# A change to a kernel

A Trainium2 kernel in raw Bass. Each change is traced through the code before it is run; then its result is given, and at the end why.

## The inputs

The reference program's inputs, by name, type and shape:

~~~text
x: float32 [4, 256, 256]
ctx_512: float32 [4, 256, 64]
L0_attn_Wq: float32 [256, 256]
L0_attn_Wk: float32 [256, 256]
L0_attn_Wv: float32 [256, 256]
L0_attn_Wo: float32 [256, 256]
L0_attn_rms_w: float32 [256]
L0_xattn_W_k: float32 [64, 64]
L0_xattn_b_k: float32 [64]
L0_xattn_ln_gamma: float32 [256]
L0_xattn_ln_beta: float32 [256]
L0_ffn_Wr: float32 [256, 8]
L0_ffn_We: float32 [8, 256, 256]
L0_ffn_be: float32 [8, 256]
~~~

## The kernel

This version passes the check below. Parts that the changes do not touch are left out, as marked.

~~~python
from contextlib import ExitStack
import numpy as np
import concourse.bass as bass
from concourse import mybir
F32 = mybir.dt.float32
F32R = mybir.dt.float32r
U32 = mybir.dt.uint32
ALU = mybir.AluOpType
ACT = mybir.ActivationFunctionType
AX_X = mybir.AxisListType.X
P = 128
B, T, D = 4, 256, 256
TILES = T // P
KC = D // P
H, DH = 16, 16
GROUPS = H * DH // P
# ... lines 17 to 19 left out
DC = 64
E, TOP = 8, 2
UNITS = TILES * E // 2
# ... lines 23 to 29 stand in the diff
C_KDEC = C_SIN + TILES * 2 * ROT
C_QDEC = C_KDEC + H
# ... lines 32 to 34 left out
C_ALL = C_IOTA + E
# ... lines 36 to 59 left out
class Count:
# ... lines 61 to 64 left out
    def tick(self):
        self.n += 1
        return 1
    def now(self):
        return self.i * self.each + self.n
def decoder_layer(nc, x, ctx, wq, wk, wv, wo, rms_w, w_k, b_k, ln_gamma, ln_beta, wr, we, be,
                  consts, decay, out):
    with ExitStack() as stack:
        def sb(name, shape, dt=F32):
            return stack.enter_context(nc.sbuf_tensor(name, shape, dt))
        def sem(name):
            return stack.enter_context(nc.semaphore(name))
# ... lines 77 to 82 left out
        w_ctx = sb("w_ctx", [DC, DC])
        w_ctxT = sb("w_ctxT", [DC, TILES * DC])
# ... lines 85 to 90 stand in the diff
        w_e_s = [sb(f"w_e_{n}", [P, KC, E * D], F32R) for n in ("hi", "lo")]
        b_e = sb("b_e", [P, D])
# ... lines 93 to 96 left out
        ident = cst[:, C_IDENT:C_IDENT + P]
        xin = sb("xin", [P, TILES, D])
        xres = sb("xres", [P, TILES, D])
# ... lines 100 to 111 stand in the diff
        rot_b = sb("rot_b", [P, TILES, 2 * H, 2, ROT])
        vpad = sb("vpad", [P, TILES, H, 2 * DH])
# ... lines 114 to 121 left out
        rms_ve = sb("rms_ve", [P, TILES])
        rms_rs = sb("rms_rs", [P, TILES])
# ... lines 124 to 134 stand in the diff
        rsum = sb("rsum", [P, TILES])
        x2 = sb("x2", [P, TILES, D])
        h3T = [sb(f"h3T_{n}", [P, KC, T], F32R) for n in ("hi", "lo")]
        lg = sb("lg", [P, TILES, E])
# ... lines 139 to 141 left out
        onehot = sb("onehot", [P, TOP, TILES, E])
        gdiff = sb("gdiff", [P, TILES])
        gexp = sb("gexp", [P, TILES])
        gden = sb("gden", [P, TILES])
# ... lines 146 to 151 stand in the diff
        acc = sb("acc", [P, TILES, D])
        outb = sb("outb", [P, TILES, D])
        bank = [stack.enter_context(nc.psum_tensor(f"bank{n}", [P, 512], F32)) for n in range(6)]
        ebank = [stack.enter_context(nc.psum_tensor(f"ebank{n}", [P, 512], F32)) for n in range(2)]
        def is_last(b):
            return isinstance(b, int) and b == B - 1
        def biases_after(b):
            return 8 if isinstance(b, int) and b >= B - 2 else 12
# ... lines 160 to 166 stand in the diff
        s_wqkv = [sem(f"{n}_loaded") for n in ("wq", "wk", "wv")]
        s_we = [sem(f"we{k}_loaded") for k in range(KC)]
        s_const = sem("pool_consts_ready")
        s_hi, s_lo = sem("weights_high_parts"), sem("weights_low_parts")
        s_be_hi, s_be_lo = sem("biases_high_parts"), sem("biases_low_part")
        s_wqkv_hi, s_wqkv_lo = sem("wqkv_high_parts"), sem("wqkv_low_parts")
# ... lines 173 to 181 stand in the diff
        s_xres = sem("residual_copied")
        s_qkv_ps, s_qk, s_v = sem("qkv_in_psum"), sem("qk_on_sbuf"), sem("v_on_sbuf")
        s_rb, s_rot, s_kd = sem("rotary_cross_terms"), sem("rotated"), sem("k_decayed")
        s_qkT_ps, s_qkT, s_qd = sem("qkT_in_psum"), sem("qkT_on_sbuf"), sem("q_decayed")
        s_st_ps, s_st = sem("state_in_psum"), sem("state_masked")
        s_sc_ps, s_sc = sem("scores_in_psum"), sem("scores_decayed")
        s_at_ps, s_at = sem("attention_in_psum"), sem("attention_on_sbuf")
        s_ss, s_y = sem("square_sums"), sem("attention_projected")
        s_rms_var, s_rms_rstd, s_x1 = sem("rms_variance"), sem("rms_rstd"), sem("x1_ready")
# ... lines 191 to 198 stand in the diff
                                         sem("expert_bias_in_psum"), sem("expert_bias_on_sbuf"), sem("biases_added"))
# ... lines 200 to 209 stand in the diff
        @block.sync
        def _(sp):
            def load_x(i):
                sp.dma_start(xin[:], x[i].rearrange("(t p) d -> p t d", p=P)).then_inc(s_x, 16)
            load_x(0)
            for n, w in enumerate((wq, wk, wv)):
                sp.dma_start(w_qkv[:, :, n * D:(n + 1) * D], w.rearrange("(c p) n -> p c n", p=P)).then_inc(s_wqkv[n], 16)
            for t in range(TILES):
                sp.dma_start(b_ctx[t * DC:(t + 1) * DC], b_k.rearrange("(p a) -> p a", a=1)).then_inc(s_bx, 16)
            sp.dma_start(dec[:], decay.rearrange("p (h n) -> p h n", h=H)).then_inc(s_dec, 16)
            sp.dma_start(w_o[:], wo.rearrange("(c p) n -> p c n", p=P)).then_inc(s_wo, 16)
            for c in range(KC):
                sp.dma_start(rms_col[:, c:c + 1], rms_w[c * P:(c + 1) * P].rearrange("(p a) -> p a", a=1)).then_inc(s_wo, 16)
            for c in range(KC):
                sp.dma_start(w_e[:, c].rearrange("p (e f) -> p e f", e=E),
                             we.rearrange("e (c p) f -> p c e f", p=P)[:, c]).then_inc(s_we[c], 16)
            sp.dma_start(gam[:], ln_gamma.partition_broadcast(P)).then_inc(s_gb, 16)
            sp.dma_start(bet[:], ln_beta.partition_broadcast(P)).then_inc(s_gb, 16)
            sp.dma_start(w_r[:], wr.rearrange("(c p) e -> p c e", p=P)).then_inc(s_wr, 16)
            sp.wait_ge(s_const, 5)
            for k in range(3):
# ... lines 231 to 237 stand in the diff
                    sp.dma_start(cin[:], ctx[i].rearrange("(t p) d -> p t d", p=P)).then_inc(s_ctx, 16)
                if experts:
                    b = i - 2
# ... lines 241 to 247 stand in the diff
        def _(pool):
            nc.gpsimd.memset(nhalf[:], -0.5).then_inc(s_const, 1)
# ... lines 250 to 253 left out
            pool.wait_ge(s_const, 5)
            def rsqrt(dst, src, i, ready, done, each=1):
# ... lines 256 to 270 stand in the diff
                    v = qk[:, t, :].rearrange("p (h a r) -> p h a r", a=2, r=DH // 2)
                    for a in range(2):
                        at = C_SIN + (t * 2 + a) * ROT
                        sin = cst[:, at:at + ROT].unsqueeze(1).to_broadcast([P, 2 * H, ROT])
                        nc.gpsimd.tensor_tensor(rot_b[:, t, :, a, :], v[:, :, 1 - a, 0:ROT], sin,
                                                ALU.mult).then_inc(s_rb, 1)
                if front:
                    pool.wait_ge(s_rot, TILES * i + 1)
                    kdec = cst[:, C_KDEC:C_KDEC + H].unsqueeze(2).to_broadcast([P, H, DH])
                    nc.gpsimd.tensor_tensor(kd[:].rearrange("p (h d) -> p h d", h=H),
                                            qk[:, 0, D:].rearrange("p (h d) -> p h d", h=H), kdec,
                                            ALU.mult).then_inc(s_kd, 1)
                if back:
                    rsqrt(rs[2], ve[2], i - 1, s_var[2], s_rstd[2])
                if front and not back:
                    pool.wait_ge(s_hi, 2)
                    nc.gpsimd.tensor_tensor(w_e_s[1][:, 0], w_e[:, 0], w_e_s[0][:, 0].bitcast(F32),
# ... lines 288 to 294 stand in the diff
            act.wait_ge(s_const, 1)
            act.activation(act_warm[:], nhalf[:], ACT.Exp)
            act.dma_start(cin[:], ctx[0].rearrange("(t p) d -> p t d", p=P)).then_inc(s_ctx, 16)
# ... lines 298 to 300 left out
            def body(i, front, back, experts):
                j = i - 1
                ln3_banks = ebank if front else bank[2:4]
                pkv_bank, sim_banks = (bank[2], bank[3:5]) if front else (bank[0], (bank[4], bank[1]))
                def high_weights(n):
                    act.wait_ge(s_wqkv[n], 16)
                    act.copy(w_qkv_s[0][:, :, n * D:(n + 1) * D], w_qkv[:, :, n * D:(n + 1) * D]).then_inc(s_wqkv_hi, 1)
                def transposed(n, b, banks, dst):
                    for t in range(TILES):
                        act.wait_ge(s_nT_ps[n], TILES * b + t + 1)
                        act.copy(dst[:, :, t * P:(t + 1) * P],
                                 banks[t][:, 0:D].rearrange("p (c n) -> p c n", c=KC)).then_inc(s_nT[n], 1)
                def queries_keys(t):
                    act.wait_ge(s_qkv_ps, TILES * i + t + 1)
                    act.copy(qk[:, t, :], bank[t][:]).then_inc(s_qk, 1)
                def values(t):
                    vp = vpad[:, t].rearrange("p (k a) n -> p k (a n)", a=2)
                    for a in range(2):
# ... lines 319 to 330 stand in the diff
                    act.copy(kT[:, t], bank[t][:, D:].rearrange("p (g n) -> p g n", g=GROUPS))
                    for k in range(4):
                        o = act.activation(qx[:, t, :, k, :], bank[t][:, 0:D].rearrange("p (g n) -> p g n", g=GROUPS),
                                           ACT.Copy, scale=cst[:, C_PICK + k:C_PICK + k + 1])
                    o.then_inc(s_qkT, 1)
                def attention_out(t):
                    act.wait_ge(s_at_ps, TILES * i + t + 1)
                    src = bank[t][:, 0:D].rearrange("p (g n) -> p g n", g=GROUPS)
                    act.activation(sqT[:, t], src, ACT.Square)
# ... lines 340 to 345 stand in the diff
                    transposed(0, i, bank[0:2], h1T[0])
                if front and not back:
                    high_weights(1)
                    high_weights(2)
                    act.wait_ge(s_wctxT_ps, 1)
# ... lines 351 to 358 stand in the diff
                    act.wait_ge(s_x, 16 * (i + 1))
# ... lines 360 to 376 stand in the diff
                    queries_keys(1)
                    head_queries(0)
                if back:
                    softmax_exp(1)
                if front:
                    values(1)
                    act.wait_ge(s_c_ps, 3 * i + 3)
                    act.copy(kv[:], bank[5][:, 0:TILES * DC].rearrange("p (t d) -> p t d", t=TILES)).then_inc(s_c, 1)
                    head_queries(1)
                if front and not back:
                    act.wait_ge(s_be, 48)
                    act.copy(b_e_s[:], b_e[:]).then_inc(s_be_hi, 1)
                    act.wait_ge(s_wr, 16)
                    act.copy(w_r_s[:, :, 0, :], w_r[:]).then_inc(s_hi, 1)
# ... lines 391 to 403 stand in the diff
                    act.wait_ge(s_gT_ps, i)
                    act.copy(gateT[:], bank[0][:, 0:T]).then_inc(s_gT, 1)
# ... lines 406 to 430 stand in the diff
                    cols = slice(t * P, (t + 1) * P)
                    nc.vector.tensor_tensor(dst[1][:, :, cols], banks[t][:, 0:D].rearrange("p (c n) -> p c n", c=KC),
                                            dst[0][:, :, cols].bitcast(F32), ALU.subtract).then_inc(s_nT_lo[n], 1)
            def add_units(b, q):
                for n in range(4 * q, 4 * q + 4):
# ... lines 436 to 438 left out
                    if n == 0:
                        dve.wait_ge(s_gate, b + 1)
                    if n == biases_after(b):
                        dve.wait_ge(s_acc, b + 1)
                    last = e == E - 1
                    if last and not (isinstance(b, int) and b == 0):
                        dve.wait_ge(s_st0 if t == 0 else s_st1, 16 * b)
                    if e:
                        dve.wait_ge(s_exd, TILES * E * b + n - 1)
# ... lines 448 to 454 stand in the diff
                ln3_banks = ebank if front else bank[2:4]
                pkv_bank, sim_banks = (bank[2], bank[3:5]) if front else (bank[0], (bank[4], bank[1]))
                vf.begin(i)
                vb.begin(j)
                def low_weights(n):
                    dve.wait_ge(s_wqkv_hi, n + 1)
                    nc.vector.tensor_tensor(w_qkv_s[1][:, :, n * D:(n + 1) * D], w_qkv[:, :, n * D:(n + 1) * D],
                                            w_qkv_s[0][:, :, n * D:(n + 1) * D].bitcast(F32),
                                            ALU.subtract).then_inc(s_wqkv_lo, 1)
                def rotate(t):
                    dve.wait_ge(s_qk, TILES * i + t + 1)
                    rows = qk[:, t, :].rearrange("p (h r) -> p h r", r=DH // 2)[:, :, 0:ROT]
                    cos = cst[:, C_COS + t * ROT:C_COS + (t + 1) * ROT].unsqueeze(1).to_broadcast([P, 4 * H, ROT])
                    ra = rot_a[:, t].rearrange("p h a r -> p (h a) r")
                    rb = rot_b[:, t].rearrange("p h a r -> p (h a) r")
                    nc.vector.tensor_tensor(ra, rows, cos, ALU.mult).then_inc(v_front, vf.tick())
                    dve.wait_ge(v_front, vf.now())
# ... lines 472 to 492 stand in the diff
                        nc.vector.tensor_tensor(probs[:, t, 4 * n:4 * n + 4, :],
                                                bank[2 + n][:].rearrange("p (h n) -> p h n", h=4),
                                                dec[:, 4 * n:4 * n + 4, :], ALU.mult).then_inc(s_sc, 1)
                def route():
                    dve.wait_ge(s_lg, i)
                    lgp = ln3_banks[0][:, 0:TILES * 2 * E].rearrange("p (t n e) -> p t e n", n=2, e=E)
                    nc.vector.tensor_reduce(lg[:], lgp, AX_X, ALU.add).then_inc(s_lg_read, 1)
                    dve.drain()
                    for t in range(TILES):
                        nc.vector.max(top[:, t, :], lg[:, t, :]).then_inc(v_back, vb.tick())
                    dve.wait_ge(v_back, vb.now())
                    nc.vector.tensor_tensor(gdiff[:], top[:, :, 1], top[:, :, 0], ALU.subtract).then_inc(s_gd, 1)
                    for t in range(TILES):
                        nc.vector.max_index(idx[:, t, :], top[:, t, :], lg[:, t, :]).then_inc(v_back, vb.tick())
                    dve.wait_ge(v_back, vb.now())
                    nc.vector.tensor_copy(idxf[:], idx[:, :, 0:TOP]).then_inc(v_back, vb.tick())
                    dve.wait_ge(v_back, vb.now())
                    iota = cst[:, C_IOTA:C_IOTA + E].unsqueeze(1).to_broadcast([P, TILES, E])
                    for k in range(TOP):
                        nc.vector.tensor_tensor(onehot[:, k], iota, idxf[:, :, k:k + 1].to_broadcast([P, TILES, E]),
                                                ALU.is_equal)
                    dve.wait_ge(s_ge, i)
                    nc.vector.tensor_scalar(gden[:], gexp[:], 1.0, None, ALU.add).then_inc(v_back, vb.tick())
                    dve.wait_ge(v_back, vb.now())
                    nc.vector.reciprocal(gw[:, 0, :], gden[:]).then_inc(v_back, vb.tick())
                    dve.wait_ge(v_back, vb.now())
                    nc.vector.tensor_tensor(gw[:, 1, :], gexp[:], gw[:, 0, :], ALU.mult).then_inc(v_back, vb.tick())
                    dve.wait_ge(v_back, vb.now())
                    for k in range(TOP):
                        nc.vector.tensor_tensor(gpart[:, k], onehot[:, k],
# ... lines 523 to 530 stand in the diff
                    nc.vector.tensor_tensor(gate_s[:, :, 32:32 + E], gate[:], gate_s[:, :, 0:E].bitcast(F32),
                                            ALU.subtract).then_inc(s_gate_s, 1)
                def late(steady=None, last=None):
                    q = steady if front else last
                    if experts and q is not None:
                        add_units(i - 2, q)
                if not front and not back:
                    for q in range(E // 2):
                        add_units(i - 2, q)
# ... lines 540 to 556 stand in the diff
                    low_parts(0, i, bank[0:2], h1T)
                if front and not back:
                    low_weights(1)
                    low_weights(2)
# ... lines 561 to 573 stand in the diff
                if back:
                    softmax_input(1)
                    residual2(0)
                if front:
                    rotate(1)
# ... lines 579 to 588 stand in the diff
                        dve.wait_ge(s_dec, 16)
                    decay_scores(0)
# ... lines 591 to 593 left out
                    nc.vector.tensor_tensor(qd[:], bank[1][:, 0:D].rearrange("p (g n) -> p g n", g=GROUPS),
                                            cst[:, C_QDEC:C_QDEC + D].rearrange("p (g n) -> p g n", g=GROUPS),
                                            ALU.mult).then_inc(s_qd, 1)
                if back:
                    low_parts(2, j, ln3_banks, h3T)
                if front:
                    dve.wait_ge(s_st_ps, i + 1)
                    nc.vector.tensor_tensor(state[:], bank[0][:, 0:D].rearrange("p (g n) -> p g n", g=GROUPS),
                                            cst[:, C_BLOCK:C_BLOCK + P].unsqueeze(1).to_broadcast([P, GROUPS, P]),
                                            ALU.mult).then_inc(s_st, 1)
# ... lines 604 to 612 left out
                if front and not back:
# ... lines 614 to 617 left out
                    for c in range(KC):
                        nc.vector.tensor_scalar(w_o[:, c, :], w_o[:, c, :], rms_col[:, c:c + 1], None,
                                                ALU.mult).then_inc(s_wo_scaled, 1)
                    dve.wait_ge(s_gb, 32)
                if front:
                    for t in range(TILES):
                        dve.wait_ge(s_ss, TILES * i + t + 1)
                        nc.vector.tensor_scalar(rms_ve[:, t:t + 1], bank[4 + t][:, 0:1], 1.0 / D, RMS_EPS,
                                                ALU.mult, ALU.add).then_inc(s_rms_var, 1)
                    dve.wait_ge(s_rms_rstd, i + 1)
                    dve.wait_ge(s_xres, i + 1)
                    for t in range(TILES):
                        dve.wait_ge(s_y, TILES * i + t + 1)
                        nc.vector.scalar_tensor_tensor(out=x1[:, t, :], in0=bank[2 + t][:, 0:D],
# ... lines 632 to 638 stand in the diff
            def split_product(dst, a, b, a_cols, b_cols):
                parts = [(0, 0), (1, 0), (0, 1)]
                for n, (ka, kb) in enumerate(parts):
                    for c in range(KC):
                        mm = pe.matmul(dst, a[ka][:, c, a_cols], b[kb][:, c, b_cols],
                                       start=(n == 0 and c == 0), stop=(n == 2 and c == KC - 1))
                return mm
            def keep_clock(n, dst):
# ... lines 647 to 656 stand in the diff
                ln3_banks = ebank if front else bank[2:4]
                pkv_bank, sim_banks = (bank[2], bank[3:5]) if front else (bank[0], (bank[4], bank[1]))
                first = isinstance(i, int) and i == 0
                def expert_unit(b, u):
                    q, t = divmod(u, TILES)
                    if is_last(b):
                        if u < 2:
                            pe.wait_ge(s_exd, TILES * E * (b - 1) + 8 + 3 + t)
                        elif u == 2:
                            pe.wait_ge(s_lg_read, b + 1)
                        elif u >= EARLY:
# ... lines 668 to 679 stand in the diff
                    pe.wait_ge(s_nT_lo[0], TILES * i + t + 1)
                    cols = slice(t * P, (t + 1) * P)
# ... lines 682 to 684 left out
                    if t == 0:
                        pe.wait_ge(s_c, 3 * i + 1)
                    elif back:
                        pe.wait_ge(s_z, TILES * i)
# ... lines 689 to 700 left out
                def state_product():
                    pe.wait_ge(s_kd, i + 1)
                    for g in range(GROUPS):
                        vg = vpad[:, 0].rearrange("p (k a) n -> p k (a n)", a=2)[:, g * PAIRS:(g + 1) * PAIRS]
                        vg = vg.rearrange("p k (u n) -> p k u n", n=DH)[:, :, 0:4:3, :]
                        mm = pe.matmul(bank[0][:, g * P:(g + 1) * P], kd[:, g * P:(g + 1) * P], vg,
                                       start=True, stop=True)
                    mm.then_inc(s_st_ps, 1)
                def attend(t):
# ... lines 710 to 713 left out
                    for g in range(GROUPS):
                        for par in range(2):
                            for q in range(PAIRS):
# ... lines 717 to 719 left out
                                mm = pe.matmul(bank[t][32 * q:32 * q + 32, g * P:(g + 1) * P], vpad[:, t, h, :],
                                               probs[:, t, h, :],
                                               start=(par == 0), stop=(par == 1 and t == 0))
                        if t == 1:
                            for q in range(PAIRS):
                                mm = pe.matmul(bank[t][32 * q:32 * q + 32, g * P:(g + 1) * P],
                                               state[:, g, 32 * q:32 * q + 32], qd[:, g, :], start=False, stop=True)
                    mm.then_inc(s_at_ps, 1)
                def project(t):
                    pe.wait_ge(s_at, TILES * i + t + 1)
                    for g in range(GROUPS):
                        mm = pe.matmul(bank[4 + t][:, 0:1], sqT[:, t, g, :], onescol[:],
                                       start=(g == 0), stop=(g == GROUPS - 1))
                    mm.then_inc(s_ss, 1)
                    for g in range(GROUPS):
                        mm = pe.matmul(bank[2 + t][:, 0:D], attT[:, t, g, :], w_o[:, g, :],
                                       start=(g == 0), stop=(g == GROUPS - 1))
                    mm.then_inc(s_y, 1)
                def late(steady=(), last=()):
                    for u in (steady if front else last) if experts else ():
                        if back or u >= EARLY:
# ... lines 741 to 758 stand in the diff
                        for t in range(TILES):
# ... lines 760 to 767 stand in the diff
                if first:
# ... lines 769 to 776 stand in the diff
                        mm = pe.matmul(sim_banks[t][:, 0:T], pkvT[half, :], kvT[half, :], start=True, stop=True)
# ... lines 778 to 784 stand in the diff
                if front:
                    if first:
                        pe.wait_ge(s_wqkv_lo, 2)
                    qkv(0)
# ... lines 789 to 795 stand in the diff
                        pe.wait_ge(s_rot, TILES * i + t + 1)
                        for b in range(2 * GROUPS):
                            mm = pe.transpose(bank[t][:, b * P:(b + 1) * P], qk[:, t, b * P:(b + 1) * P], ident)
                        mm.then_inc(s_qkT_ps, 1)
                        if t == 0:
                            for c in range(TILES):
                                mm = pe.transpose(bank[5][:, c * DC:(c + 1) * DC], kvT[0:DC, c * P:(c + 1) * P], ident[0:DC, 0:DC])
                            mm.then_inc(s_c_ps, 1)
                            late(steady=(7,))
                            if not experts:
                                keep_clock(2, ebank[0])
                    pe.wait_ge(s_c, 3 * i + 3)
# ... lines 808 to 818 left out
                if back:
                    pe.wait_ge(s_lo, 1 + KC)
                    for t in range(TILES):
                        pe.wait_ge(s_nT_lo[2], TILES * j + t + 1)
                        for n in range(2):
                            for c in range(KC):
                                w = w_r_s[:, c] if n == 0 else w_r_s[:, c, 0]
                                dst = ln3_banks[0][:, t * 2 * E:(t * 2 + 2 - n) * E]
                                mm = pe.matmul(dst, h3T[n][:, c, t * P:(t + 1) * P], w,
# ... lines 828 to 837 left out
                if back:
# ... lines 839 to 842 left out
                    for t in range(TILES):
                        mm = pe.transpose(bank[0][:, t * P:(t + 1) * P], gate_s[:, t, :].bitcast(F32), ident)
                    mm.then_inc(s_gT_ps, 1)
                if front:
                    project(1)
                elif back:
                    expert_unit(j, 3)
                if back:
                    pe.wait_ge(s_gT, i)
                    for t in range(TILES):
                        mm = pe.matmul(bank[1][:, t * D:(t + 1) * D], gateT[:, t * P:(t + 1) * P], b_e_s[:],
                                       start=True, stop=True)
                    mm.then_inc(s_gb_ps, 1)
# ... lines 856 to 862 stand in the diff
def kernel(**inputs):
# ... lines 864 to 873 left out
    args.append(nc.dram_tensor("out_0", (B, T, D), F32, kind="ExternalOutput").ap())
# ... lines 875 to 877 left out
~~~

## The check

Each version is built for the chip and then run in the instruction-level simulator with its race detector on. The run must end, and the outputs must be finite and agree with the reference within bounds. A version can fail by a data race, a semaphore race, a deadlock, NaN or inf, wrong values, a read of memory that it has not written, or a refusal by the build. The simulator fills memory that was never written with NaN and refuses most reads of bytes that still belong to an earlier tile.

## Change 1, to the kernel above

~~~diff
--- before.py
+++ after.py
@@ -23,7 +23,7 @@
 EARLY = 6
 LN_EPS, RMS_EPS, SIM_EPS = 1e-5, 1e-5, 1e-6
 SIM_SCALE = T ** -0.5
-FRONT_STEPS, BACK_STEPS = 2, 16
+FRONT_STEPS, BACK_STEPS = 2, 15
 C_IDENT = 0
 C_COS = C_IDENT + P
 C_SIN = C_COS + TILES * ROT
@@ -85,6 +85,7 @@
         b_ctx = sb("b_ctx", [TILES * DC, 1])
         gam = sb("gam", [P, T])
         bet = sb("bet", [P, T])
+        nbet = sb("nbet", [P, T])
         w_r = sb("w_r", [P, KC, E])
         w_r_s = sb("w_r_hi_lo", [P, KC, 2, E], F32R)
         w_e = sb("w_e", [P, KC, E * D])
@@ -100,12 +101,14 @@
         cin = sb("cin", [P, TILES, DC])
         ctxT = sb("ctxT", [DC, T])
         kvT = sb("kvT", [TILES * DC, T])
+        ksum = sb("ksum", [TILES * DC, 1])
+        kshift = sb("kshift", [TILES * DC, 1])
         kv = sb("kv", [P, TILES, DC])
         stats = [sb(f"stats{n}", [P, TILES, 6]) for n in range(4)]
         mv = [sb(f"mv{n}", [P, TILES, 2]) for n in range(4)]
         ve = [sb(f"ve{n}", [P, TILES]) for n in range(4)]
         rs = [sb(f"rs{n}", [P, TILES]) for n in range(4)]
-        norm = [sb(f"norm{n}", [P, TILES, D]) for n in range(3)]
+        norm = sb("norm", [P, TILES, D])
         h1T = [sb(f"h1T_{n}", [P, KC, T], F32R) for n in ("hi", "lo")]
         qk = sb("qk", [P, TILES, 2 * D])
         rot_a = sb("rot_a", [P, TILES, 2 * H, 2, ROT])
@@ -124,11 +127,13 @@
         x1 = sb("x1", [P, TILES, D])
         pT = sb("pT", [P, KC, T])
         pkvT = sb("pkvT", [TILES * DC, P])
-        sim_b = sb("sim_b", [P, TILES])
-        z = sb("z", [P, TILES, T])
+        mu3 = [sb(f"mu3_{n}", [P, TILES]) for n in range(2)]
+        nmu3 = sb("nmu3", [P, TILES])
+        x1c = sb("x1c", [P, TILES, D])
+        sim_sq = sb("sim_sq", [P, TILES, T])
+        ssq = sb("ssq", [P, TILES])
         zg = sb("zg", [P, TILES, T])
         zb = sb("zb", [P, TILES, T])
-        zmax = sb("zmax", [P, TILES])
         nmax = sb("nmax", [P, TILES])
         ez = sb("ez", [P, TILES, T])
         esum = sb("esum", [P, TILES])
@@ -146,6 +151,7 @@
         gw = sb("gw", [P, TOP, TILES])
         gpart = sb("gpart", [P, TOP, TILES, E])
         gate = sb("gate", [P, TILES, E])
+        gate_y = sb("gate_y", [P, TILES, E])
         gate_s = sb("gate_parts", [P, TILES, P], F32R)
         gateT = sb("gateT", [P, T], F32R)
         biases = sb("biases", [P, TILES, D])
@@ -160,7 +166,8 @@
         def expert_bank(b, u):
             if isinstance(b, int) and b == B - 2 and u >= EARLY:
                 return bank[5 if u == 6 else 0]
-            return bank[u] if 2 <= u < (EARLY if is_last(b) else 4) else ebank[(u + 1) % 2]
+            own = EARLY if is_last(b) else 4 if isinstance(b, int) and b == B - 2 else 0
+            return bank[u] if 2 <= u < own else ebank[(u + 1) % 2]
         s_x, s_ctx = sem("x_loaded"), sem("ctx_loaded")
         s_cst, s_dec, s_wo, s_wx, s_bx, s_gb, s_wr, s_be = (
             sem(f"{n}_loaded") for n in ("consts", "decay", "wo", "wctx", "bctx", "gamma_beta", "wr", "be"))
@@ -173,9 +180,9 @@
         v_front, v_back = sem("vector_front_step"), sem("vector_back_step")
         s_wo_scaled = sem("wo_scaled")
         s_wctxT_ps, s_wctxT = sem("wctxT_in_psum"), sem("wctxT_ready")
-        s_var = [sem(f"ln{n}_variance") for n in (1, 2, 3)]
-        s_rstd = [sem(f"ln{n}_rstd") for n in (1, 2, 3)]
-        s_norm = [sem(f"ln{n}_normalized") for n in (1, 2, 3)]
+        s_var = {n: sem(f"ln{n + 1}_variance") for n in (0, 2)}
+        s_rstd = {n: sem(f"ln{n + 1}_rstd") for n in (0, 2)}
+        s_norm = sem("ln1_normalized")
         s_nT_ps = [sem(f"ln{n}_transposed") for n in (1, 2, 3)]
         s_nT = [sem(f"ln{n}_T_on_sbuf") for n in (1, 2, 3)]
         s_nT_lo = [sem(f"ln{n}_T_low_part") for n in (1, 2, 3)]
@@ -191,8 +198,10 @@
         s_c_ps, s_c = sem("context_step_in_psum"), sem("context_step_on_sbuf")
         s_pk_ps, s_pk = sem("pkv_in_psum"), sem("pkv_on_sbuf")
         s_sim = sem("similarity_in_psum")
-        s_sv, s_sr, s_sb = sem("sim_variance"), sem("sim_rstd"), sem("sim_shift")
-        s_z, s_nm, s_ez, s_x2 = (sem("sim_normalized"), sem("sim_negmax"), sem("sim_exp"), sem("x2_ready"))
+        s_sq, s_sv, s_sr = sem("sim_squares"), sem("sim_variance"), sem("sim_rstd")
+        s_z, s_nm, s_ez, s_x2 = (sem("sim_scaled"), sem("sim_negmax"), sem("sim_exp"), sem("x2_ready"))
+        s_mu3, s_x1c = sem("x1_mean"), sem("x1_centered")
+        s_ksum, s_kshift, s_nbet = sem("context_row_sums"), sem("context_shift"), sem("beta_negated")
         s_gate_s = sem("gate_parts_ready")
         s_lg, s_lg_read, s_gd, s_ge, s_gate = sem("logits"), sem("logits_read"), sem("gate_difference"), sem("gate_exp"), sem("gates_ready")
         s_gT_ps, s_gT, s_gb_ps, s_gb_sb, s_acc = (sem("gatesT_in_psum"), sem("gatesT_on_sbuf"),
@@ -200,10 +209,10 @@
         s_ex, s_exd = sem("expert_pair_in_psum"), sem("expert_products_added")
         s_st0, s_st1 = sem("tile0_stored"), sem("tile1_stored")
         block = stack.enter_context(nc.Block())
-        def passes(eng, body):
+        def passes(body):
             body(0, True, False, False)
             body(1, True, True, False)
-            with eng.Fori(2, B) as i:
+            for i in range(2, B):
                 body(i, True, True, True)
             body(B, False, True, True)
             body(B + 1, False, False, True)
@@ -231,7 +240,7 @@
                 sp.dma_start(b_e[32 * k:32 * k + E], be).then_inc(s_be, 16)
             def body(i, front, back, experts):
                 if front and back:
-                    sp.wait_ge(s_norm[0], TILES * i)
+                    sp.wait_ge(s_norm, TILES * i)
                     sp.wait_ge(s_xres, i)
                     load_x(i)
                     sp.wait_ge(s_c_ps, 3 * (i - 1) + 1)
@@ -241,7 +250,7 @@
                     for t, done in ((0, s_st0), (1, s_st1)):
                         sp.wait_ge(s_exd, TILES * E * (b + 1) - 1 + t)
                         sp.dma_start(out[b].rearrange("(t p) d -> p t d", p=P)[:, t, :], outb[:, t, :]).then_inc(done, 16)
-            passes(sp, body)
+            passes(body)
             sp.wait_ge(s_st0, 16 * B)
             sp.wait_ge(s_st1, 16 * B)
         @block.gpsimd
@@ -256,15 +265,15 @@
                 pool.wait_ge(ready, each * (i + 1))
                 nc.gpsimd.tensor_tensor(dst[:], src[:], nhalf[:], ALU.pow).then_inc(done, 1)
             def body(i, front, back, experts):
-                if back:
-                    rsqrt(rs[1], ve[1], i - 1, s_var[1], s_rstd[1])
                 if front:
                     rsqrt(rs[0], ve[0], i, s_var[0], s_rstd[0])
+                if back and front:
+                    rsqrt(rs[3], ve[3], i - 1, s_sv, s_sr)
                 if experts:
                     pool.wait_ge(s_gb_sb, i - 1)
                     pool.wait_ge(s_exd, TILES * E * (i - 2) + biases_after(i - 2))
                     nc.gpsimd.tensor_tensor(acc[:], acc[:], biases[:], ALU.add).then_inc(s_acc, 1)
-                if back:
+                if back and not front:
                     rsqrt(rs[3], ve[3], i - 1, s_sv, s_sr)
                 for t in range(TILES if front else 0):
                     pool.wait_ge(s_qk, TILES * i + t + 1)
@@ -288,7 +297,7 @@
                                             ALU.subtract).then_inc(s_lo, 1)
                 if front:
                     rsqrt(rms_rs, rms_ve, i, s_rms_var, s_rms_rstd, TILES)
-            passes(pool, body)
+            passes(body)
         @block.scalar
         def _(act):
             act.dma_start(cst[:], consts).then_inc(s_cst, 16)
@@ -319,12 +328,21 @@
                         o = nc.scalar.copy(vp[:, :, a * 48:a * 48 + DH],
                                            bank[2 + t][:, 0:D].rearrange("p (k a n) -> p k a n", a=2, n=DH)[:, :, a, :])
                     o.then_inc(s_v, 1)
-                def normalize_similarities(t):
-                    act.activation(z[:, t], sim_banks[t][:, 0:T], ACT.Identity, bias=sim_b[:, t:t + 1],
-                                   scale=rs[3][:, t:t + 1]).then_inc(s_z, 1)
+                def square_similarities(t):
+                    act.activation(sim_sq[:, t], sim_banks[t][:, 0:T], ACT.Square,
+                                   accum_out=ssq[:, t:t + 1]).then_inc(s_sq, 1)
+                def center_x1(t):
+                    act.activation(x1c[:, t], x1[:, t], ACT.Identity, bias=nmu3[:, t:t + 1]).then_inc(s_x1c, 1)
+                def center_context():
+                    act.activation(kvT[:], bank[5][:, 0:T], ACT.Identity, bias=b_ctx[:],
+                                   accum_out=ksum[:]).then_inc(s_ksum, 1)
+                    act.wait_ge(s_ksum, i + 1)
+                    act.activation(kshift[:], ksum[:], ACT.Identity, bias=b_ctx[:], scale=-1.0 / T).then_inc(s_kshift, 1)
+                    act.wait_ge(s_kshift, i + 1)
+                    act.activation(kvT[:], bank[5][:, 0:T], ACT.Identity, bias=kshift[:]).then_inc(s_c, 1)
                 def softmax_exp(t):
                     act.wait_ge(s_nm, TILES * j + t + 1)
-                    act.activation(ez[:, t], zb[:, t], ACT.Exp, bias=nmax[:, t:t + 1],
+                    act.activation(ez[:, t], zb[:, t], ACT.Exp, bias=nmax[:, t:t + 1], scale=-1.0,
                                    accum_out=esum[:, t:t + 1]).then_inc(s_ez, 1)
                 def head_queries(t):
                     act.wait_ge(s_qkT_ps, TILES * i + t + 1)
@@ -340,6 +358,11 @@
                     act.copy(attT[:, t], src).then_inc(s_at, 1)
                 if back:
                     transposed(1, j, bank[4:6], pT)
+                if back:
+                    act.wait_ge(s_pk_ps, i)
+                    act.activation(pkvT[:], pkv_bank[:, 0:P], ACT.Copy, scale=-SIM_SCALE).then_inc(s_pk, 1)
+                    act.wait_ge(s_mu3, i)
+                    center_x1(0)
                 if front and not back:
                     high_weights(0)
                 if front:
@@ -351,8 +374,10 @@
                     for t in range(TILES):
                         act.copy(w_ctxT[:, t * DC:(t + 1) * DC], bank[4][0:DC, 0:DC]).then_inc(s_wctxT, 1)
                 if back:
-                    act.wait_ge(s_pk_ps, i)
-                    act.activation(pkvT[:], pkv_bank[:, 0:P], ACT.Copy, scale=SIM_SCALE).then_inc(s_pk, 1)
+                    act.wait_ge(s_sim, i)
+                    square_similarities(0)
+                    square_similarities(1)
+                    center_x1(1)
                 if front:
                     act.wait_ge(s_c_ps, 3 * i + 1)
                     act.copy(ctxT[:], bank[5][0:DC, 0:T]).then_inc(s_c, 1)
@@ -360,17 +385,13 @@
                     if back:
                         act.wait_ge(s_x1, TILES * i)
                     act.copy(xres[:], xin[:]).then_inc(s_xres, 1)
-                if back:
-                    act.wait_ge(s_sb, i)
-                    normalize_similarities(0)
-                    normalize_similarities(1)
                 if front:
                     queries_keys(0)
                     values(0)
                     act.wait_ge(s_c_ps, 3 * i + 2)
                     if not back:
                         act.wait_ge(s_bx, 32)
-                    act.activation(kvT[:], bank[5][:, 0:T], ACT.Identity, bias=b_ctx[:]).then_inc(s_c, 1)
+                    center_context()
                 if back:
                     softmax_exp(0)
                 if front:
@@ -391,13 +412,18 @@
                     for c in range(KC):
                         act.wait_ge(s_we[c], 16)
                         act.copy(w_e_s[0][:, c], w_e[:, c]).then_inc(s_hi, 1)
+                    act.wait_ge(s_gb, 32)
+                    act.mul(nbet[:], bet[:], -1.0).then_inc(s_nbet, 1)
                 if back:
                     transposed(2, j, ln3_banks, h3T[0])
                 if front:
                     attention_out(0)
                 if back:
                     act.wait_ge(s_gd, i)
-                    act.activation(gexp[:], gdiff[:], ACT.Exp).then_inc(s_ge, 1)
+                    act.wait_ge(s_rstd[2], i)
+                    for t in range(TILES):
+                        o = act.activation(gexp[:, t:t + 1], gdiff[:, t:t + 1], ACT.Exp, scale=rs[2][:, t:t + 1])
+                    o.then_inc(s_ge, 1)
                 if front:
                     attention_out(1)
                 if back:
@@ -406,25 +432,31 @@
                     act.wait_ge(s_gb_ps, i)
                     if experts:
                         act.wait_ge(s_acc, i - 1)
-                    act.copy(biases[:], bank[1][:].rearrange("p (t n) -> p t n", t=TILES)).then_inc(s_gb_sb, 1)
-            passes(act, body)
+                    for t in range(TILES):
+                        o = act.activation(biases[:, t], bank[1][:, t * D:(t + 1) * D], ACT.Identity, bias=mu3[j % 2][:, t:t + 1])
+                    o.then_inc(s_gb_sb, 1)
+            passes(body)
         @block.vector
         def _(dve):
             vf, vb = Count(FRONT_STEPS), Count(BACK_STEPS)
-            def ln_stats(n, src, ready):
+            def ln_stats(n, src):
                 for t in range(TILES):
-                    nc.vector.bn_stats(stats[n][:, t, :], src(t))
+                    nc.vector.bn_stats(stats[n][:, t, :], src[:, t, :])
                 dve.drain()
                 for t in range(TILES):
                     nc.vector.bn_aggr(mv[n][:, t, :], stats[n][:, t, :])
                 dve.drain()
-                nc.vector.tensor_scalar(ve[n][:], mv[n][:, :, 1], SIM_EPS if n == 3 else LN_EPS, None,
-                                        ALU.add).then_inc(ready, 1)
-            def ln_apply(n, src, b):
-                dve.wait_ge(s_rstd[n], b + 1)
+            def ln_variance(n):
+                nc.vector.tensor_scalar(ve[n][:], mv[n][:, :, 1], LN_EPS, None, ALU.add).then_inc(s_var[n], 1)
+            def x1_means(b):
+                nc.vector.tensor_scalar(ve[1][:], mv[1][:, :, 1], LN_EPS, SIM_EPS, ALU.add, ALU.mult)
+                nc.vector.tensor_scalar(nmu3[:], mv[1][:, :, 0], 1.0 / T, -1.0, ALU.add, ALU.mult)
+                nc.vector.tensor_scalar(mu3[b % 2][:], mv[1][:, :, 0], 1.0 / T, None, ALU.add).then_inc(s_mu3, 1)
+            def normalize_x(b):
+                dve.wait_ge(s_rstd[0], b + 1)
                 for t in range(TILES):
-                    nc.vector.tensor_scalar(norm[n][:, t, :], src[:, t, :], mv[n][:, t, 0:1], rs[n][:, t:t + 1],
-                                            ALU.subtract, ALU.mult).then_inc(s_norm[n], 1)
+                    nc.vector.tensor_scalar(norm[:, t, :], xin[:, t, :], mv[0][:, t, 0:1], rs[0][:, t:t + 1],
+                                            ALU.subtract, ALU.mult).then_inc(s_norm, 1)
             def low_parts(n, b, banks, dst):
                 for t in range(TILES):
                     dve.wait_ge(s_nT[n], TILES * b + t + 1)
@@ -448,7 +480,7 @@
                     nc.vector.scalar_tensor_tensor(
                         out=outb[:, t, :] if last else acc[:, t, :],
                         in0=expert_bank(b, u)[:, (e % 2) * D:(e % 2 + 1) * D],
-                        scalar=gate[:, t, e:e + 1], in1=acc[:, t, :] if e else x2[:, t, :],
+                        scalar=gate_y[:, t, e:e + 1], in1=acc[:, t, :] if e else x2[:, t, :],
                         op0=ALU.mult, op1=ALU.add).then_inc(s_exd, 1)
             def body(i, front, back, experts):
                 j = i - 1
@@ -472,21 +504,19 @@
                     dve.wait_ge(s_rb, 2 * (TILES * i + t + 1))
                     nc.vector.tensor_tensor(rows, ra, rb, ALU.add).then_inc(s_rot, 1)
                 def softmax_input(t):
+                    nc.vector.scalar_tensor_tensor(out=zg[:, t], in0=sim_banks[t][:, 0:T], scalar=rs[3][:, t:t + 1],
+                                                   in1=gam[:], op0=ALU.mult, op1=ALU.mult).then_inc(s_z, 1)
                     dve.wait_ge(s_z, TILES * j + t + 1)
-                    nc.vector.tensor_tensor(zg[:, t], z[:, t], gam[:], ALU.mult)
-                    dve.drain()
-                    nc.vector.tensor_tensor_reduce(out=zb[:, t], in0=zg[:, t], in1=bet[:], scale=1.0,
-                                                   scalar=-3.0e38, op0=ALU.add, op1=ALU.max,
-                                                   accum_out=zmax[:, t:t + 1]).then_inc(v_back, vb.tick())
-                    dve.wait_ge(v_back, vb.now())
-                    nc.vector.tensor_scalar(nmax[:, t:t + 1], zmax[:, t:t + 1], -1.0, None,
-                                            ALU.mult).then_inc(s_nm, 1)
+                    nc.vector.tensor_tensor_reduce(out=zb[:, t], in0=zg[:, t], in1=nbet[:], scale=1.0,
+                                                   scalar=3.0e38, op0=ALU.add, op1=ALU.min,
+                                                   accum_out=nmax[:, t:t + 1]).then_inc(s_nm, 1)
                 def residual2(t):
                     dve.wait_ge(s_ez, TILES * j + t + 1)
                     nc.vector.reciprocal(rsum[:, t:t + 1], esum[:, t:t + 1]).then_inc(v_back, vb.tick())
                     dve.wait_ge(v_back, vb.now())
+                    dve.wait_ge(s_x1c, TILES * j + t + 1)
                     nc.vector.scalar_tensor_tensor(out=x2[:, t, :], in0=ez[:, t], scalar=rsum[:, t:t + 1],
-                                                   in1=x1[:, t, :], op0=ALU.mult, op1=ALU.add).then_inc(s_x2, 1)
+                                                   in1=x1c[:, t, :], op0=ALU.mult, op1=ALU.add).then_inc(s_x2, 1)
                 def decay_scores(t):
                     for n in range(QUADS):
                         dve.wait_ge(s_sc_ps, QUADS * (TILES * i + t) + n + 1)
@@ -523,8 +553,10 @@
                                                 gw[:, k, :].unsqueeze(2).to_broadcast([P, TILES, E]),
                                                 ALU.mult).then_inc(v_back, vb.tick())
                     dve.wait_ge(v_back, vb.now())
-                    nc.vector.tensor_tensor(gate[:], gpart[:, 0], gpart[:, 1], ALU.add).then_inc(s_gate, 1)
-                    dve.wait_ge(s_gate, i)
+                    nc.vector.tensor_tensor(gate[:], gpart[:, 0], gpart[:, 1], ALU.add).then_inc(v_back, vb.tick())
+                    dve.wait_ge(v_back, vb.now())
+                    nc.vector.tensor_tensor(gate_y[:], gate[:], rs[2][:].unsqueeze(2).to_broadcast([P, TILES, E]),
+                                            ALU.mult).then_inc(s_gate, 1)
                     nc.vector.tensor_copy(gate_s[:, :, 0:E], gate[:]).then_inc(v_back, vb.tick())
                     nc.vector.tensor_copy(gate_s[:, :, 64:64 + E], gate[:]).then_inc(v_back, vb.tick())
                     dve.wait_ge(v_back, vb.now())
@@ -540,17 +572,16 @@
                     return
                 if back:
                     dve.wait_ge(s_x1, TILES * i)
-                    ln_stats(1, lambda t: x1[:, t, :], s_var[1])
+                    ln_stats(1, x1)
+                    x1_means(j)
                 if front:
                     dve.wait_ge(s_x, 16 * (i + 1))
-                    ln_stats(0, lambda t: xin[:, t, :], s_var[0])
-                if back:
-                    ln_apply(1, x1, j)
+                    ln_stats(0, xin)
+                    ln_variance(0)
                 late(steady=0, last=0)
                 if front:
-                    ln_apply(0, xin, i)
+                    normalize_x(i)
                 late(steady=1)
-                late(steady=2)
                 if front and not back:
                     low_weights(0)
                 if front:
@@ -561,13 +592,15 @@
                     dve.wait_ge(s_cst, 16)
                 late(last=1)
                 if back:
-                    dve.wait_ge(s_sim, i)
-                    ln_stats(3, lambda t: sim_banks[t][:, 0:T], s_sv)
+                    dve.wait_ge(s_sq, TILES * i)
+                    dve.wait_ge(s_mu3, i)
+                    nc.vector.scalar_tensor_tensor(out=ve[3][:], in0=ssq[:], scalar=1.0 / T, in1=ve[1][:],
+                                                   op0=ALU.mult, op1=ALU.add).then_inc(s_sv, 1)
+                late(steady=2, last=2)
+                if back:
+                    if not experts:
+                        dve.wait_ge(s_nbet, 1)
                     dve.wait_ge(s_sr, i)
-                    nc.vector.scalar_tensor_tensor(out=sim_b[:], in0=mv[3][:, :, 0], scalar=-1.0, in1=rs[3][:],
-                                                   op0=ALU.mult, op1=ALU.mult).then_inc(s_sb, 1)
-                late(last=2)
-                if back:
                     softmax_input(0)
                 if front:
                     rotate(0)
@@ -579,10 +612,9 @@
                 if back:
                     residual2(1)
                     dve.wait_ge(s_x2, TILES * i)
-                    ln_stats(2, lambda t: x2[:, t, :], s_var[2])
+                    ln_stats(2, x2)
+                    ln_variance(2)
                 late(steady=3)
-                if back:
-                    ln_apply(2, x2, j)
                 late(last=3)
                 if front:
                     if not back:
@@ -632,7 +664,7 @@
                                                        scalar=rms_rs[:, t:t + 1], in1=xres[:, t, :],
                                                        op0=ALU.mult, op1=ALU.add).then_inc(s_x1, 1)
                 assert (not front or vf.n == vf.each) and (not back or vb.n == vb.each), (vf.n, vb.n)
-            passes(dve, body)
+            passes(body)
         @block.tensor
         def _(pe):
             pe.wait_ge(s_cst, 16)
@@ -647,10 +679,11 @@
                 for _ in range(n):
                     pe.matmul(dst[:], ident, cst[:, 0:512], start=True, stop=True)
             def transposes(n, b, banks):
+                src, ready = ((norm, s_norm), (x1, s_x1), (x2, s_x2))[n]
                 for t in range(TILES):
-                    pe.wait_ge(s_norm[n], TILES * b + t + 1)
+                    pe.wait_ge(ready, TILES * b + t + 1)
                     for c in range(KC):
-                        mm = pe.transpose(banks[t][:, c * P:(c + 1) * P], norm[n][:, t, c * P:(c + 1) * P], ident)
+                        mm = pe.transpose(banks[t][:, c * P:(c + 1) * P], src[:, t, c * P:(c + 1) * P], ident)
                     mm.then_inc(s_nT_ps[n], 1)
             def body(i, front, back, experts):
                 j = i - 1
@@ -668,12 +701,13 @@
                             pe.wait_ge(s_exd, TILES * E * b + 3 + t)
                     elif u == 1:
                         pe.wait_ge(s_lg_read, b + 1)
-                    elif u in (2, 3):
-                        pe.wait_ge(s_x1, TILES * (b + 1) + t + 1)
-                    elif isinstance(b, int) and b == B - 2 and u >= EARLY:
-                        pass
-                    elif u >= 4:
-                        pe.wait_ge(s_exd, TILES * E * b + (0 if u < 6 else 8) + 3 + t)
+                    elif isinstance(b, int) and b == B - 2 and u >= 2:
+                        if u < 4:
+                            pe.wait_ge(s_x1, TILES * (b + 1) + t + 1)
+                        elif u < EARLY:
+                            pe.wait_ge(s_exd, TILES * E * b + 3 + t)
+                    elif u >= 2:
+                        pe.wait_ge(s_exd, TILES * E * b + 4 * (q - 1) + 3 + t)
                     split_product(expert_bank(b, u)[:], h3T, w_e_s, slice(t * P, (t + 1) * P),
                                   slice(2 * q * D, 2 * (q + 1) * D)).then_inc(s_ex, 1)
                 def qkv(t):
@@ -741,18 +775,11 @@
                             expert_unit(i - 2, u)
                 if front and back and not experts:
                     keep_clock(3, ebank[0])
-                late(steady=(0, 1, 2, 3, 4), last=(0, 1))
+                late(steady=(0,), last=(0, 1))
                 if back:
                     transposes(1, j, bank[4:6])
-                late(steady=(5,), last=(2,))
-                if front:
-                    if experts:
-                        pe.wait_ge(s_gb_sb, i - 1)
-                    pe.wait_ge(s_ctx, 16 * (i + 1))
-                    transposes(0, i, bank[0:2])
-                if back:
-                    if experts and front:
-                        pe.wait_ge(s_exd, TILES * E * (i - 2) + 7)
+                late(steady=(1,), last=(2,))
+                if back:
                     pe.wait_ge(s_c, 3 * i)
                     pe.wait_ge(s_nT[1], TILES * i)
                     for c in range(TILES):
@@ -760,8 +787,12 @@
                             mm = pe.matmul(pkv_bank[t * DC:(t + 1) * DC, 0:P], kv[:, c, :], pT[:, c, t * P:(t + 1) * P],
                                            start=(c == 0), stop=(c == TILES - 1))
                     mm.then_inc(s_pk_ps, 1)
-                late(last=(3,))
-                if front:
+                late(steady=(2,), last=(3,))
+                if front:
+                    if experts:
+                        pe.wait_ge(s_gb_sb, i - 1)
+                    pe.wait_ge(s_ctx, 16 * (i + 1))
+                    transposes(0, i, bank[0:2])
                     for t in range(TILES):
                         mm = pe.transpose(bank[5][0:DC, t * P:(t + 1) * P], cin[:, t, :], ident)
                     mm.then_inc(s_c_ps, 1)
@@ -769,8 +800,6 @@
                     pe.wait_ge(s_wx, 16)
                     pe.transpose(bank[4][0:DC, 0:DC], w_ctx[:], ident[0:DC, 0:DC]).then_inc(s_wctxT_ps, 1)
                 if back:
-                    if experts and front:
-                        pe.wait_ge(s_exd, TILES * E * (i - 2) + 8)
                     pe.wait_ge(s_pk, i)
                     for t in range(TILES):
                         half = slice(t * DC, (t + 1) * DC)
@@ -778,7 +807,7 @@
                     mm.then_inc(s_sim, 1)
                 if first:
                     keep_clock(1, ebank[0])
-                late(steady=(6,), last=(4, 5, 6, 7))
+                late(steady=(3, 4), last=(4, 5, 6, 7))
                 if back and not front:
                     pe.wait_ge(s_exd, TILES * E * (i - 2) + 8)
                     keep_clock(6, bank[2])
@@ -789,7 +818,9 @@
                     if first:
                         pe.wait_ge(s_wctxT, TILES)
                     pe.matmul(bank[5][:, 0:T], w_ctxT[:], ctxT[:], start=True, stop=True).then_inc(s_c_ps, 1)
+                    late(steady=(5,))
                     qkv(1)
+                    late(steady=(6,))
                     for t in range(TILES):
                         if t == 0:
                             pe.wait_ge(s_c, 3 * i + 2)
@@ -856,7 +887,7 @@
                 if back and not front:
                     for u in range(4, EARLY):
                         expert_unit(j, u)
-            passes(pe, body)
+            passes(body)
 _INS = ["x", "ctx_512", "L0_attn_Wq", "L0_attn_Wk", "L0_attn_Wv", "L0_attn_Wo", "L0_attn_rms_w",
         "L0_xattn_W_k", "L0_xattn_b_k", "L0_xattn_ln_gamma", "L0_xattn_ln_beta",
         "L0_ffn_Wr", "L0_ffn_We", "L0_ffn_be"]
~~~

### Trace

**Step 1. Hunks in order.**
- `BACK_STEPS` goes from 16 to 15.
- New buffers are `nbet`, `ksum`, `kshift`, `mu3`, `nmu3`, `x1c`, `sim_sq`, `ssq` and `gate_y`. `norm` becomes one buffer; `z`, `zmax` and `sim_b` go.
- `expert_bank`: batches below B-2 use only `ebank`.
- Semaphores: the layer-norm dicts shrink, `s_norm` is single, and `s_sq`, `s_mu3`, `s_x1c`, `s_ksum`, `s_kshift`, `s_nbet` are new.
- `passes` is unrolled in Python.
- Pool: `rs[1]` goes; `rs[3]` moves before the bias add when `front`.
- Scalar: squares, centering, context centering, `nbet`, gate exp with scale, biases plus `mu3`.
- Vector: `ln_apply` for 1 and 2 goes, softmax is sign-flipped, `late(2)` moves, `gate_y` is added.
- Tensor: `transposes` reads `norm`, `x1`, `x2` with `s_norm`, `s_x1`, `s_x2`; expert units are re-spread and waits change.

**Step 2. Does the algebra hold?** `ksum` is the row sum plus T·b. `kshift = -ksum/T + b` is minus the raw mean, so `kvT` is centered over 256 columns. That removes the mean of `x1` from `pkv` and the mean of `sim`. `ve[3] = ssq/T + (var+LN_EPS)*SIM_EPS` matches the dropped rstd factor. With `scale=-SIM_SCALE`, `zb` is the negated logit, `ALU.min` yields minus the maximum, and `scale=-1.0` in Exp restores the sign. The softmax row sums to 1, so `mu3 = mean + 1/T` centers `x2`, and `biases` adds it back. `gate_y` and the gate exp's scale carry `rs[2]`. Values agree.

**Step 3. Step counts.** `softmax_input` loses one `v_back` tick per t, two in all. `route` gains one, at `gate`. 16-2+1 = 15, so the assert holds.

**Step 4. New operands.** `rs[2]` in `gate_y`: the Vector queue no longer waits on `s_rstd[2]`. It waits on `s_ge`, and the Scalar queue raises that only after `act.wait_ge(s_rstd[2], i)`. Ordered. `nbet` is written in pass 0, and pass 1 waits `s_nbet` 1. `nmu3` is covered by the increment on the later `mu3` instruction of the same in-order engine, and center_x1 waits `s_mu3`. `x1c` is guarded by `s_x1c`; its rewrite waits for the next `s_mu3`, which follows `residual2`. `softmax_input` takes one PSUM input, which the Trainium skill's PSUM page allows on VectorE.

**Step 5. Deadlock in a steady pass, i=2, b=0, j=1?** PE order: u0, x1 transposes, u1, pkv, u2, x and ctx transposes, sim, u3, u4, qkv(0), context product, u5, qkv(1), u6, rotary transposes with u7. Vector order: stats, n0-3, normalize, n4-7, low parts, `s_sv`, n8-11, softmax 0, rotate 0, softmax 1, residual 0, rotate 1, residual 1, stats 2, n12-15.
- n4-7 need u3, which needs sim and `s_norm`; both come earlier.
- n8-11 need u5, which sits before qkv(1). qkv(1) waits `s_z` 4, given by softmax 1, which needs qkv(0), Scalar's `qk` copy and the Pool.
- Pool: `rs[3]`, then `s_exd` 12 after n8-11, then rotary.

No cycle in the printed lines.

**Step 6. Expert waits.** u2 (`ebank[1]`) waits 3, past n0 and n2 of u0. u3 waits 4. u4 waits 7, u5 waits 8, u6 waits 11, u7 waits 12. Each covers the previous unit in its bank. In pass 4, b=2: u2, u3 in banks 2, 3 wait `s_x1` 7, 8; u6, u7 in banks 5 and 0 follow `s_nT[1]` and `s_pk`. `biases_after` is 8, and the Pool adds before its `rs[3]`; n8 waits `s_acc` 3. Consistent.

**Step 7. Similarity banks.** In front passes these are banks 3 and 4. Vector reads follow `s_sr`, hence `s_sq`, so the Scalar reads are over. qkv(1) overwrites bank 3 after `pe.wait_ge(s_z, TILES * i)`, now raised by the last Vector reader. Closed.

**Step 8. What did the removed `s_norm[2]` order?** Before, the Vector queue ran

`late(steady=3)`, then `ln_apply(2, x2, j)`.

So `transposes(2, j, ln3_banks)`, waiting for `s_norm[2]`, also waited for n12-15 of the previous batch. Those adds read u6 in `ebank[1]` and u7 in `ebank[0]`, and front passes have `ln3_banks = ebank`.

Now `src, ready = ((norm, s_norm), (x1, s_x1), (x2, s_x2))[n]` makes it wait for `s_x2`. `residual2(0)` and `residual2(1)` raise it before `ln_stats(2, x2)`, `ln_variance(2)` and `late(steady=3)`.

Pass 2: `s_x2` reaches 3 and 4 while n12-15 have not been issued. The PE has already issued u6 (after `s_exd` 11) and u7 (after 12). On `s_x2` 3 it may transpose into `ebank[0]`, where n13 and n15 still have to read u7; on 4 into `ebank[1]`, where n12 and n14 still read u6. n12 additionally waits for `s_acc` 1 from the Pool, widening the window.

**Step 9. Does anything else order it?** The nearest printed PE waits are `s_rot` 2i+2, raised before `residual2(1)`, and `s_c` 3i+3, raised by the Scalar engine after `values(1)`. Neither implies n12-15. A PE wait for `s_sc` would, because `decay_scores(0)` follows `late(steady=3)`. The order of calls between `s_c` 3i+3 and the logits is left out, and so is any `s_exd` wait there. The printed lines supply no order. The PSUM page says the hardware neither arbitrates nor stalls same-bank accesses by two engines.

**Step 10. Remaining places.** `x2` and `x1` are rewritten only after `low_parts(2)` and `s_x1c`/`s_sim` respectively, so the direct PE reads are over. In pass 4 `ln3_banks` is banks 2-3, guarded by `s_exd` plus 8. SBUF shrinks by about 1 KiB.

**Step 11. Forecast.** The arithmetic, counts and queue order should hold. The fault is the lost order between the steady `late(steady=3)` reads of `ebank` and the layer-norm 3 transposes into `ebank`, first in pass 2. A data race on PSUM is expected; the left-out PE lines are the chief chance of a pass.

Verdict before the run: it fails with a data race (chance of passing: 40 in 100).

### Result

The version passed the check. It also gave the right result on a Trainium2 chip.

## Why change 1 passed

A near version failed with a data race:

~~~text
RaceCondition: Single-core race (core 0)
WRITE(mu3) without proper synchronization with prior op READ(mu3) which is Activation instruction #85, but this WRITE is only synchronized with Activation instructions through #83.
Prior Instruction I-331 : ACT Activation wait:S[expert_bias_in_psum]>=1 out=[dt.float32@biases_set:[[512, 128], [1, 256]]] in=[dt.float32@bank1_set:[[512, 128], [1, 256]], dt.float32@mu3_set:[[2, 128], [1, 1]], 1, 0] func=ActivationFunctionType.Identity 
[cut]
~~~

From that version to this one:

~~~diff
--- before.py
+++ after.py
@@ -128,5 +128,5 @@
         pT = sb("pT", [P, KC, T])
         pkvT = sb("pkvT", [TILES * DC, P])
-        mu3 = sb("mu3", [P, TILES])
+        mu3 = [sb(f"mu3_{n}", [P, TILES]) for n in range(2)]
         nmu3 = sb("nmu3", [P, TILES])
         x1c = sb("x1c", [P, TILES, D])
@@ -434,5 +434,5 @@
                         act.wait_ge(s_acc, i - 1)
                     for t in range(TILES):
-                        o = act.activation(biases[:, t], bank[1][:, t * D:(t + 1) * D], ACT.Identity, bias=mu3[:, t:t + 1])
+                        o = act.activation(biases[:, t], bank[1][:, t * D:(t + 1) * D], ACT.Identity, bias=mu3[j % 2][:, t:t + 1])
                     o.then_inc(s_gb_sb, 1)
             passes(body)
@@ -449,8 +449,8 @@
             def ln_variance(n):
                 nc.vector.tensor_scalar(ve[n][:], mv[n][:, :, 1], LN_EPS, None, ALU.add).then_inc(s_var[n], 1)
-            def x1_means():
+            def x1_means(b):
                 nc.vector.tensor_scalar(ve[1][:], mv[1][:, :, 1], LN_EPS, SIM_EPS, ALU.add, ALU.mult)
                 nc.vector.tensor_scalar(nmu3[:], mv[1][:, :, 0], 1.0 / T, -1.0, ALU.add, ALU.mult)
-                nc.vector.tensor_scalar(mu3[:], mv[1][:, :, 0], 1.0 / T, None, ALU.add).then_inc(s_mu3, 1)
+                nc.vector.tensor_scalar(mu3[b % 2][:], mv[1][:, :, 0], 1.0 / T, None, ALU.add).then_inc(s_mu3, 1)
             def normalize_x(b):
                 dve.wait_ge(s_rstd[0], b + 1)
@@ -574,5 +574,5 @@
                     dve.wait_ge(s_x1, TILES * i)
                     ln_stats(1, x1)
-                    x1_means()
+                    x1_means(j)
                 if front:
                     dve.wait_ge(s_x, 16 * (i + 1))
~~~

The place most easily broken is `mu3`. Vector writes it in `x1_means(j)` at the head of a pass; Scalar reads it at the end, as the bias of the `biases` activation.

With one buffer, pass 2 rewrites it after only `dve.wait_ge(s_x1, TILES * i)`. That wait reaches back through `s_y` to `s_at`, raised by `attention_out`, which Scalar issues before `biases`. The message shows the gap: activation #85, waiting for `expert_bias_in_psum` 1 (pass 1), reads `mu3`, and the write is ordered only through #83. That #83 is the last `attention_out` copy is likely; the message does not name it.

`mu3[b % 2]` and `mu3[j % 2]` put batches 0 and 1 in different slots. Slot 0 is next written in pass 3. Before that, Vector passes `low_parts(0, i, bank[0:2], h1T)` in pass 2, whose `dve.wait_ge(s_nT[n], TILES * b + t + 1)` needs Scalar copies queued after pass 1's `biases`. Slot 1 is covered the same way by pass 3 before pass 4 writes it. The unrolled `for i in range(2, B):` makes `j % 2` a plain integer.

The deciding rule, from the message, is that a write must be synchronized with the earlier read. The chip result is a separate observation.

The trace in hindsight. Step 8 was made the verdict. Its reading that `s_norm[2]` gave way to `s_x2`, raised before `late(steady=3)`, is right. "On `s_x2` 3 it may transpose into `ebank[0]`" assumed that the PE reaches that call before any wait that follows n12-15. The printed code shows only that `s_x2` alone is not such an order. Step 9 itself named `s_sc` as one that would do, since `decay_scores(0)` follows `late(steady=3)`, yet step 11 took an unproved gap for a race. No race was reported in the passing version; what orders the pair is not printed.

Step 4 checked `nmu3` only for write before read, and named `mu3` only as the instruction that carries the increment. It never asked when the `biases` activation's `bias=mu3[j % 2][:, t:t + 1]` finishes relative to the next `x1_means`. Following `s_x1` back to `s_at`, ahead of `biases` on Scalar, shows why two slots are needed, and `low_parts(0, ...)` shows why two suffice. The other numbers recounted hold.

To carry over. When a change keeps a small value alive to the end of a pass in a software pipeline, trace the next write's waits back to the last reader on the other engine, and count the slots needed. A removed wait proves a race only once the remaining order of both accesses is known.
